# A change to a kernel

A Trainium2 kernel in raw Bass. Each change is traced through the code before it is run; then its result is given, and at the end why.

## The inputs

The reference program's inputs, by name, type and shape:

~~~text
x: float32 [8, 512, 512]
ctx_1024: float32 [8, 512, 512]
g_xattn: float32 [2]
g_ffn: float32 [2]
L0_xattn_W_Q: float32 [512, 512]
L0_xattn_b_Q: float32 [512]
L0_xattn_W_K: float32 [512, 512]
L0_xattn_b_K: float32 [512]
L0_xattn_W_V: float32 [512, 512]
L0_xattn_b_V: float32 [512]
L0_xattn_W_O: float32 [512, 512]
L0_xattn_b_O: float32 [512]
L0_ffn_w_gate: float32 [2048, 512]
L0_ffn_w_up: float32 [2048, 512]
L0_ffn_w_down: float32 [512, 2048]
L1_ffn_weight: float32 [512, 512]
L1_ffn_bias: float32 [512]
L1_ffn_delta_w: float32 [512, 16]
L1_ffn_delta_act: float32 [1]
~~~

## The kernel

This version passes the check below. Parts that the changes do not touch are left out, as marked.

~~~python
import concourse.bass as bass
import concourse.mybir as mybir
from contextlib import ExitStack
F32, F32R, BF16 = mybir.dt.float32, mybir.dt.float32r, mybir.dt.bfloat16
ALU = mybir.AluOpType
ACT = mybir.ActivationFunctionType
AX = mybir.AxisListType
P = 128
EPS = 1e-5
ROUND = 12582912.0
class Clock:
    def __init__(self, period, batches):
# ... lines 13 to 17 left out
        for n, (time, rank, name, args) in enumerate(self.steps):
# ... lines 19 to 21 left out
    def unrolled(self, engine, window, late={}):
        order = self.order(late)
        shifts = [shift for shift, _, _ in order]
        for it in range(-max(shifts), self.batches - min(shifts)):
# ... lines 26 to 28 left out
    def run(self, engine, window, late={}):
# ... lines 30 to 38 left out
        for it in range(-max(shifts), lo):
# ... lines 40 to 43 left out
        for it in range(hi, self.batches - min(shifts)):
            emit(it)
def run_joined(engine, first, then, join, scale, between=None):
# ... lines 47 to 52 left out
        for shift, name, args in order:
# ... lines 54 to 61 left out
    for it in range(-max(shifts), lo):
# ... lines 63 to 70 left out
    for _, step, it, shift, name, args in sorted(joined, key=lambda entry: entry[0]):
# ... lines 72 to 77 left out
    for it in range(hi2, ck2.batches - min(shifts2)):
        emit(ck2, order2, window2, it)
PASSED = {}
def wait_count(engine, sem, it, shift, per_batch, count, unit=1):
    offset = (shift * per_batch + count) * unit
    value = it * (per_batch * unit) + offset
    if isinstance(it, int):
        if value <= 0:
            return
    else:
        assert (1 + shift) * per_batch + count > 0
    window, reached = PASSED.get((id(engine), id(sem)), (None, 0))
    if window is it and reached >= offset:
        return
    PASSED[id(engine), id(sem)] = (it, offset)
    engine.wait_ge(sem, value)
def sync_wait(sp, held, *args):
    wait_count(sp, *args)
    sp.sem_inc(held, 1)
def clear_semaphores(nc):
    used = sorted(nc.released_uncleared_semaphores)
    first, last = used[0], used[-1]
    assert len(set(used)) == last - first + 1
    with nc.Block() as block:
        @block.sync
        def _(sp):
            sp.sem_clear(range(first, last + 1))
class Turns:
# ... lines 106 to 109 left out
    def bank(self, *key):
        return self.banks[self.turn[key] % len(self.banks)]
    def wait_free(self, engine, it, *key):
# ... lines 113 to 121 left out
def attention_phase(nc, NB, keep0, keep1, x, ctx_in, w_q, b_q, w_k, b_k, w_v, b_v, spill, attn_t, ctx_t, ffn_w, w_o, b_o, weight, delta_w,
                    delta_act, g_xattn, g_ffn, w1_code, code_t):
    S, D = x.shape[1], x.shape[2]
    DH = 32
    T, C, G, J = S // P, D // P, D // P, P // DH
    SCALE = float(DH) ** -0.5
    HI, LO = 0, 1
    Q, K = 0, 1
    STAGE = 4
# ... lines 131 to 147 left out
    ident = k1("ident", [P, P])
# ... lines 149 to 154 left out
    wbuf = k0("wbuf", [P, 3, C, 2, D], F32R)
    place["wo"] = here()
    wo = k0("wo", [P, C, 2, D], F32R)
    place["part"] = here()
    part = k0("part", [P, 2, 2, S], F32R)
    coef = k0("coef", [P, 3])
    wcode = nc.alloc_sbuf_tensor_at("wcode", [P, 3 * CH, 16, P], BF16, offset=place["wbuf"])[:]
    bo = nc.alloc_sbuf_tensor_at("bo", [P, D], F32, offset=place["part"])[:]
# ... lines 163 to 166 left out
    with ExitStack() as ctx:
        def sb(name, shape, dt):
            return ctx.enter_context(nc.sbuf_tensor("a_" + name, shape, dt))
        def pb(name):
            return ctx.enter_context(nc.psum_tensor("a_" + name, [P, 512], F32))
        def sem(name):
            return ctx.enter_context(nc.semaphore("a_" + name))
        w = {n: wbuf[:, i] for i, n in enumerate("qkv")}
# ... lines 175 to 180 stand in the diff
        stack = sb("stack", [P, G, 2, J, S], F32R)
        v = sb("v", [P, T, D], F32)
        probs = sb("probs", [P, T, J, S], F32)
        acc = sb("acc", [P, J, S], F32)
# ... lines 185 to 202 left out
        wmag = probs[:, T - 1].rearrange("p j s -> p (j s)")
        def unit(k):
            per = wsrc[k // CH].shape[1] // CH
            return per, wsrc[k // CH][:, k % CH * per:(k % CH + 1) * per, :]
        work = [pb("work0"), pb("work1")]
# ... lines 208 to 217 stand in the diff
        qk_full, qk_hi, qk_lo = sem("qk_full"), sem("qk_hi"), sem("qk_lo")
        v_full, v_done = sem("v_full"), sem("v_done")
        mt_full, mt_done = sem("mt_full"), sem("mt_done")
# ... lines 221 to 225 left out
        held = sem("held")
# ... lines 227 to 235 left out
        stacked = [[sem(f"stacked{g}_{n}") for n in "qk"] for g in range(G)]
# ... lines 237 to 243 left out
        at = dict(load=(-860, -850, -740, -730), ln1=(-827, -822, -667, -662), norm=(-796, -786, -636, -626), tload=6, spill=20, act_norm=3, act_turn=4, dve_turn=8,
                  act_qk=6, dve_qk=11, act_v=8, dve_max=5, act_exp=5, mt=-46, mrow=8, act_mt=3, acc=12, pv=7, den=28,
                  recip=34, recip_step=16, norm_out=98, bias=108, store=118, pool_ln=9)
# ... lines 247 to 307 left out
        def read_out(pe, it, shift, who):
# ... lines 309 to 312 left out
            elif kind == "qk":
                wait_count(pe, qk_hi, it, shift, 2 * G, 2 * n + who[2] + 1)
                wait_count(pe, qk_lo, it, shift, 2 * G, 2 * n + who[2] + 1)
# ... lines 316 to 318 left out
        for shift, name, args in ck.order():
            if name == "t":
                users.append((shift, ("t", args[0])))
            elif name in ("qk", "v") and args[-1] == 0:
# ... lines 323 to 329 stand in the diff
                def load_biases():
                    for n, src in enumerate((b_q, b_k, b_v)):
                        sp.dma_start(brow[n * G:(n + 1) * G, :], src.rearrange("(g p) -> g p", p=P)).then_inc(bias_loaded, 16)
                def load_small():
                    sp.dma_start(gates[:, 0], g_xattn.partition_broadcast(P)).then_inc(small_loaded, 16)
# ... lines 335 to 355 stand in the diff
                                .then_inc(q_loaded, 16)
                    elif name == "ctstore":
                        n, = args
                        sync_wait(sp, held, t_lo, it, shift, 2 * T, 2 * T)
                        sync_wait(sp, held, t_hi, it, shift, 2 * T, 2 * T)
                        half = slice(n * C // 2, (n + 1) * C // 2)
                        sp.dma_start(ctx_t[bass.ds(b, 1)].rearrange("o p (c n) -> (o p) c n", c=C)[:, half],
                                     ct[:, half].rearrange("p c h s -> p c (h s)").bitcast(F32)).then_inc(ct_stored, 16)
                    elif name == "spill":
                        g, side = args
                        sync_wait(sp, held, qk_lo, it, shift, 2 * G, 2 * g + side + 1)
                        sync_wait(sp, held, stacked[g][side], it, shift, 1, 0, 48)
                        sp.dma_start(spill[g, side].rearrange("h p s -> p h s"), part[:, side].bitcast(F32))\
                            .then_inc(spilled[side], 16)
                    elif name == "fill":
                        g, side = args
                        sync_wait(sp, held, spilled[side], it, shift, G, g + 1, 16)
                        sync_wait(sp, held, s_full, it, shift, G * T * J, (g - G + 1) * T * J)
                        for n, h in enumerate((HI, LO, HI) if side == Q else (HI, HI, LO)):
                            sp.dma_start(stack[DH * n:DH * (n + 1), g, side].bitcast(F32),
                                         spill[g, side, h].rearrange("(j r) s -> r j s", j=J))\
                                .then_inc(stacked[g][side], 16)
                    elif name == "mrow":
                        g, = args
                        sync_wait(sp, held, mt_done, it, shift, G, g + 1)
                        sp.dma_start(stack[96:97, g, Q].bitcast(F32), mrow[:, g % 2, :].bitcast(F32))\
                            .then_inc(mrow_put[g % 2], 16)
                    elif name == "store":
                        g, = args
                        sync_wait(sp, held, biased, it, shift, G, g + 1)
                        sp.dma_start(attn_t[bass.ds(b, 1), g], attn[:, g % 2, :]).then_inc(stored[g % 2], 16)
                    elif name == "uload":
# ... lines 388 to 392 left out
                        if SUM_FIRST <= n < SUM_FIRST + UNITS and args[1] == "sum":
# ... lines 394 to 396 left out
                            per, src = unit(k)
                            sp.dma_start(wsum[:].rearrange("p (o i) -> p o i", o=per), src).then_inc(s_loaded, 16)
                        if n in CODE_IN and args[1] == "code":
# ... lines 400 to 404 left out
                            per, src = unit(k)
                            sp.dma_start(wsum[:].rearrange("p (o i) -> p o i", o=per), src).then_inc(u_loaded, 16)
# ... lines 407 to 422 left out
                    elif name == "boload" and b == NB - 1:
                        sp.wait_ge(spilled[Q], 16 * G * NB)
                        sp.wait_ge(spilled[K], 16 * G * NB)
# ... lines 426 to 434 left out
            def _(pe):
                pe.wait_ge(pool_consts, 2)
                pe.wait_ge(consts, 1)
                def turn_biases():
                    pe.wait_ge(bias_loaded, 48)
                    nc.tensor.transpose(den[:, 0:3 * G], brow[:], ident[0:3 * G, 0:3 * G]).then_inc(bias_turned, 1)
                def add_up(k):
                    for j in range(J):
                        last = nc.tensor.matmul(den[DH * j:DH * (j + 1), :], ones[:], probs[:, k, j, :], start=k == 0, stop=k == T - 1)
                    return last
                def window(it, shift, name, args):
                    if name == "t":
                        i, = args
                        if isinstance(it, int) and it + shift == 0 and i == T - 1:
                            turn_biases()
                        if i < T:
                            wait_count(pe, ln_done, it, shift, T, i + 1)
                        else:
# ... lines 453 to 467 stand in the diff
                            wait_count(pe, t_lo, it, shift, 2 * T, n)
                            turns.wait_free(pe, it, "qk", g, side)
                        src = xt if side == Q else ct
                        for n, (a, m) in enumerate(PASSES):
                            last = nc.tensor.matmul(turns.bank("qk", g, side)[:], w["qk"[side]][:, c, a, g * P:(g + 1) * P],
                                                    src[:, c, m, :], start=c == 0 and n == 0, stop=c == C - 1 and n == 2)
                        if c == C - 1:
                            last.then_inc(qk_full, 1)
                    elif name == "v":
# ... lines 477 to 483 stand in the diff
                            turns.wait_free(pe, it, "v", i)
                        for n, (a, m) in enumerate(PASSES):
                            last = nc.tensor.matmul(turns.bank("v", i)[:], ct[:, c, a, i * P:(i + 1) * P], w["v"][:, c, m, :],
# ... lines 487 to 489 left out
                    elif name == "max":
                        g, i = args
                        j, t = i // T, i % T
                        if i == 0:
                            wait_count(pe, stacked[g][Q], it, shift, 1, 1, 48)
                            wait_count(pe, stacked[g][K], it, shift, 1, 1, 48)
                        wait_count(pe, mx_done, it, shift, G * T * J, g * T * J + i - 1)
                        nc.tensor.matmul(mx[i % 2][:], stack[0:96, g, Q, j, t * P:(t + 1) * P], stack[0:96, g, K, j, :],
                                         start=True, stop=True).then_inc(mx_full, 1)
                    elif name == "mt":
# ... lines 500 to 502 left out
                        nc.tensor.transpose(den[0:J * T, 0:P], negmax[:, g % 2].rearrange("p j t -> p (j t)"), ident[:])\
                            .then_inc(mt_full, 1)
                    elif name == "score":
                        g, i = args
                        k, j = i // J, i % J
                        if i == 0:
                            if isinstance(it, int) and it + shift == 0 and g == 0:
# ... lines 510 to 512 left out
                        nc.tensor.matmul(sc[i % 2][:], stack[0:97, g, K, j, k * P:(k + 1) * P], stack[0:97, g, Q, j, :],
                                         start=True, stop=True).then_inc(s_full, 1)
                    elif name in ("pv", "pv_last"):
# ... lines 516 to 529 left out
                        for j in range(J):
                            h = g * J + j
                            last = nc.tensor.matmul(pvb[DH * j:DH * (j + 1), :], v[:, k, h * DH:(h + 1) * DH], probs[:, k, j, :],
                                                    start=k == 0, stop=k == T - 1)
                        last.then_inc(pv_full, 1)
                    elif name == "den":
# ... lines 536 to 548 left out
                            pe.wait_ge(w_step, 1)
                        for j in range(J):
                            last = nc.tensor.matmul(den[DH * j:DH * (j + 1), :], ones[:], acc[:, j, :], start=True, stop=True)
                        last.then_inc(den_full, 1)
# ... lines 553 to 561 stand in the diff
                    nc.scalar.activation(cact[:, 0:1], cact[:, 0:1], ACT.Tanh, scale=BETA).then_inc(tanh_done, 1)
                    nc.scalar.activation(cw, cw, ACT.Tanh, scale=BETA).then_inc(tanh_done, 1)
                    act.wait_ge(tanh_done, 2)
                    nc.scalar.activation(cact[:, 1:2], cact[:, 0:1], ACT.Exp, scale=RANGE * LN2).then_inc(exp2_done, 1)
                    nc.scalar.activation(cw, cw, ACT.Exp, scale=RANGE * LN2).then_inc(exp2_done, 1)
                def put_biases():
                    act.wait_ge(bias_turned, 1)
                    nc.scalar.activation(bias[:].rearrange("p n g -> p (n g)"), den[:, 0:3 * G], ACT.Copy).then_inc(bias_done, 1)
                    act.wait_ge(bias_done, 1)
                def window(it, shift, name, args):
                    if name == "t":
# ... lines 573 to 576 left out
                        if i == T:
                            wait_count(act, qk_full, it, shift, 2 * G, 0)
                            wait_count(act, v_full, it, shift, T, 0)
                            wait_count(act, ct_stored, it, shift, 2, 0, 16)
# ... lines 581 to 597 stand in the diff
                        wait_count(act, ln_rstd, it, shift, T, i + 1)
# ... lines 599 to 606 stand in the diff
                        wait_count(act, pv_full, it, shift, G * T, i + 1 - T)
                        nc.scalar.activation(v[:, i, :], turns.bank("v", i)[:], ACT.Copy).then_inc(v_done, 1)
                    elif name == "mt":
# ... lines 610 to 612 left out
                        nc.scalar.activation(mrow[:, g % 2, :], den[0:J * T, 0:P], ACT.Copy).then_inc(mt_done, 1)
                    elif name == "score":
# ... lines 615 to 622 left out
                        nc.scalar.activation(probs[:, k, j, :], sc[i % 2][:], ACT.Exp, scale=SCALE).then_inc(exp_done, 1)
                    elif name == "bias":
                        g, = args
                        wait_count(act, attn_done, it, shift, G, g + 1)
                        nc.scalar.activation(attn[:, g % 2, :], attn[:, g % 2, :], ACT.Identity,
                                             bias=bias[:, 2, g:g + 1]).then_inc(biased, 1)
# ... lines 629 to 635 left out
                    elif name == "uround" and (it + shift) * G + args[0] in CODE_IN:
# ... lines 637 to 643 left out
                        nc.scalar.activation(half, half, ACT.Copy, scale=scale_w[:, k // CH:k // CH + 1], bias=ROUND).then_inc(u_round, 1)
                    elif name == "wohigh" and it + shift == NB - 1:
# ... lines 646 to 648 left out
                        nc.scalar.activation(wo[:, :, HI, :], wsum[:].rearrange("p (c e) -> p c e", c=C), ACT.Copy).then_inc(wo_hi, 1)
                ck.unrolled(act, window, dict(score=at["act_exp"], t=at["act_turn"], qk=at["act_qk"], v=at["act_v"], norm=at["act_norm"], mt=at["act_mt"]))
            @block.vector
            def _(dve):
# ... lines 653 to 656 left out
                def quantise(n):
                    c, step = (n - 6) // 6, n if n < 6 else 6 + (n - 6) % 6
                    u, m = wsum[:], wmag
                    if n >= 6:
                        u, m = u[:, c * D:(c + 1) * D], m[:, c * D:(c + 1) * D]
# ... lines 662 to 682 left out
                        ins = nc.vector.tensor_tensor(u, u, m, ALU.add)
                    elif step == 10:
                        ins = nc.vector.tensor_tensor(u, u, m, ALU.subtract)
# ... lines 686 to 695 stand in the diff
                        stage_wait(dve, it, shift, i)
                        wait_count(dve, ln_mv, it, shift, T, i - T + 1)
                        nc.vector.bn_stats(stats[:, i, :], stage[:, i, :]).then_inc(ln_stats, 1)
                        wait_count(dve, ln_stats, it, shift, T, i + 1)
                        wait_count(dve, ln_nmean, it, shift, T, i - T + 1)
# ... lines 701 to 708 stand in the diff
                        wait_count(dve, t_hi, it, shift, 2 * T, i + 1)
# ... lines 710 to 727 stand in the diff
                            for n in range(3, 6):
                                quantise(n)
                    elif name == "max":
                        g, i = args
# ... lines 732 to 752 left out
                    elif name == "wscale" and it + shift == 3:
# ... lines 754 to 757 left out
                        nc.vector.tensor_scalar(mean_w[:], wtot[:], 1.0 / (N * D), EPS, ALU.mult, ALU.max).then_inc(w_step, 1)
# ... lines 759 to 767 left out
                    elif name == "uclip" and (it + shift) * G + args[0] in CODE_IN:
                        g, h = args
                        k = CODE_IN[(it + shift) * G + g]
                        half = slice(h * 1024, (h + 1) * 1024)
# ... lines 772 to 774 left out
                        nc.vector.tensor_scalar(codes[:, 2 * h:2 * h + 2], wsum[:, half].rearrange("p (a n) -> p a n", a=2), ROUND, 1.0, ALU.subtract, ALU.min).then_inc(u_clip, 1)
# ... lines 776 to 779 left out
                    elif name == "wolow" and it + shift == NB - 1:
                        dve.wait_ge(wo_hi, 1)
                        nc.vector.tensor_tensor(wo[:, :, LO, :], wsum[:].rearrange("p (c e) -> p c e", c=C), wo[:, :, HI, :].bitcast(F32),
                                                ALU.subtract).then_inc(wo_lo, 1)
# ... lines 784 to 787 left out
                ck.unrolled(dve, window, dict(max=at["dve_max"], t=at["dve_turn"], qk=at["dve_qk"]))
            @block.gpsimd
            def _(pool):
                nc.gpsimd.memset(ident[:], 0.0).then_inc(pool_consts, 1)
                pool.wait_ge(pool_consts, 1)
                nc.gpsimd.affine_select(out=ident[:], in_=ident[:], compare_op=ALU.not_equal, fill=1.0, base=0,
                                        pattern=[[-1, P]], channel_multiplier=1).then_inc(pool_consts, 1)
                pool.wait_ge(pool_consts, 2)
                pool.wait_ge(consts, 1)
                def ones_row():
# ... lines 798 to 804 stand in the diff
                    if name == "ln1":
                        i, = args
                        wait_count(pool, ln_mv, it, shift, T, i + 1)
# ... lines 808 to 817 left out
                        if isinstance(it, int) and it + shift == 0 and i == T - 1:
                            ones_row()
                    elif name == "acc" and not (it + shift == NB - 1 and args[0] == G - 1):
# ... lines 821 to 826 left out
                        nc.gpsimd.tensor_tensor(acc[:, j], probs[:, 0, j] if k == 1 else acc[:, j], probs[:, k, j], ALU.add)\
                            .then_inc(acc_done, 1)
                ck.unrolled(pool, window, dict(ln1=at["pool_ln"]))
    return dict(wo=wo, wo_at=place["wo"], wcode_at=place["wbuf"], free_at=place["part"] + 4 * D, wcode=wcode, bo=bo, coef=coef, gates=gates, cact=cact, ident=ident, eps=eps, mhalf=mhalf, minus=minus)
def ffn_steps(nc, ctx, NB, banks, weights, x, attn_t, x_out, ln_out):
    S, D = x.shape[1], x.shape[2]
# ... lines 833 to 836 left out
    T, C, M = S // P, D // P, N // 512
    R = N // P
    assert wcode.shape[1] == 3 * M
    HI, LO = 0, 1
# ... lines 841 to 844 left out
    def sb(name, shape, dt):
        place[name] = -(-nc.sbuf_base // 32) * 32
        return ctx.enter_context(nc.sbuf_tensor("b_" + name, shape, dt))
    def sem(name):
        return ctx.enter_context(nc.semaphore("b_" + name))
    held = sem("held")
# ... lines 851 to 892 left out
    W = 100
# ... lines 894 to 907 left out
    def sync(sp):
        def window(it, shift, name, args):
            t = args[0]
            b = it + shift
            if name == "load":
                sync_wait(sp, held, x1_done, it, shift, T, t - X4 + 1)
                sp.dma_start(xin[:, t % X4, :], x[bass.ds(b, 1), t * P:(t + 1) * P, :]).then_inc(x_loaded[t % X4], 16)
                sync_wait(sp, held, a_lo, it, shift, T, t - 1)
                sync_wait(sp, held, a_hi, it, shift, T, t - 1)
                sp.dma_start(araw[:, t % 2], attn_t[bass.ds(b, 1), :, :, t * P:(t + 1) * P]
                             .rearrange("o c p s -> (o p) c s")).then_inc(a_loaded[t % 2], 16)
            elif name == "xturn":
                sync_wait(sp, held, xcode_done, it, shift, T, t + 1)
                sync_wait(sp, held, gu_full, it, shift, T * M, (t - 1) * M)
                sp.dma_start_transpose(xq[:, t % 2], xcode[:, t % 2, :]).then_inc(xq_put[t % 2], 16)
            elif name == "hturn":
                sync_wait(sp, held, hcode_done, it, shift, T, t + 1)
                sync_wait(sp, held, d_full, it, shift, T, t - 1)
                sp.dma_start_transpose(hq[:, t % 2], hcode[:, t % 2, :]).then_inc(hq_put[t % 2], 16)
            elif name == "store":
                sync_wait(sp, held, x2_done, it, shift, T, t + 1)
                sp.dma_start(x_out[bass.ds(b, 1), t * P:(t + 1) * P, :], xo[:, t % 2, :]).then_inc(stored[t % 2], 16)
            elif name == "nstore":
                sync_wait(sp, held, n_done, it, shift, T, T)
                sync_wait(sp, held, n_rstd, it, shift, T, T)
# ... lines 933 to 970 left out
    def scalar(act):
        def window(it, shift, name, args):
            t = args[0]
            if name == "split":
                wait_count(act, a_loaded[t % 2], it, shift, T // 2, t // 2 + 1, 16)
                wait_count(act, o_full, it, shift, T, t - 1)
                nc.scalar.activation(apart[:, t % 2, HI], araw[:, t % 2], ACT.Copy).then_inc(a_hi, 1)
            elif name == "norm":
# ... lines 979 to 981 left out
                nc.scalar.activation(xn[:, t % 2, :], x1[:, t % X4, :], ACT.Identity, scale=rstd[:],
                                     bias=nbias[:]).then_inc(ln_done, 1)
            elif name == "quant":
                wait_count(act, scaled, it, shift, T, t + 1)
                nc.scalar.activation(xn[:, t % 2, :], xn[:, t % 2, :], ACT.Copy, scale=tok[:, t % X4, 3:4],
                                     bias=ROUND).then_inc(xq_ready, 1)
            elif name == "xcode":
                wait_count(act, xq_ready, it, shift, T, t + 1)
                wait_count(act, xq_put[t % 2], it, shift, T // 2, t // 2, 16)
                nc.scalar.activation(xcode[:, t % 2, :], xn[:, t % 2, :], ACT.Copy, bias=-ROUND).then_inc(xcode_done, 1)
# ... lines 992 to 999 left out
            elif name == "hquant":
                wait_count(act, h_step, it, shift, T * 5, t * 5 + 4)
                nc.scalar.activation(hid[:, t % 2, :], hid[:, t % 2, :], ACT.Copy, scale=htok[:, t % 2, 3:4],
                                     bias=ROUND).then_inc(hq_ready, 1)
        return ck, window, dict(gu=at["sig"], norm=at["act_norm"], quant=at["act_quant"], hquant=at["act_hquant"])
    def vector(dve):
        def window(it, shift, name, args):
# ... lines 1007 to 1013 left out
            elif name == "ln1":
# ... lines 1015 to 1020 left out
                dve.sem_inc(held, 1)
# ... lines 1022 to 1066 left out
            elif name == "hcode":
                wait_count(dve, hq_ready, it, shift, T, t + 1)
                wait_count(dve, hq_put[t % 2], it, shift, T // 2, t // 2, 16)
                nc.vector.tensor_scalar(hcode[:, t % 2, :], hid[:, t % 2, :], ROUND, None, ALU.subtract).then_inc(hcode_done, 1)
# ... lines 1071 to 1077 left out
            elif name == "ln2":
# ... lines 1079 to 1084 left out
                dve.sem_inc(held, 1)
                nc.vector.bn_aggr(mv2[:], stats2[:]).then_inc(n_mv, 1)
        return ck, window, dict(o=at["x1"], hid=at["hid"], down=at["x2"])
    def gpsimd(pool):
        def window(it, shift, name, args):
            t = args[0]
            if name == "split":
# ... lines 1092 to 1095 left out
                nc.gpsimd.tensor_tensor(apart[:, t % 2, LO], araw[:, t % 2], apart[:, t % 2, HI].bitcast(F32),
                                        ALU.subtract).then_inc(a_lo, 1)
# ... lines 1098 to 1123 left out
    last = NB * T
    def o_read(engine):
        engine.wait_ge(x1_done, last)
    def o_ended(engine):
        engine.wait_ge(o_full, last)
    def gu_read(engine):
        engine.wait_ge(sig_done, last * M)
        engine.wait_ge(hid_done, last * M)
    def gu_ended(engine):
        engine.wait_ge(gu_full, last * M)
    def a_read(engine):
        engine.wait_ge(a_hi, last)
        engine.wait_ge(a_lo, last)
    def d_read(engine):
        engine.wait_ge(x2_done, last)
    def put(engine, b, t):
        engine.wait_ge(stored[t % 2], 16 * ((b * T + t) // 2 + 1))
    def norm_put(engine, b):
        engine.wait_ge(n_stored, 16 * (b + 1))
# ... lines 1143 to 1145 left out
def final_steps(nc, ctx, NB, banks, weights, ffn, x, ctx_in, ctx_t, ln_in, w1_code, bias_in, x_out):
    S, D = x.shape[1], x.shape[2]
    cact, gates, ident, eps, mhalf, minus = (weights[n] for n in ("cact", "gates", "ident", "eps", "mhalf", "minus"))
    T, C = S // P, D // P
# ... lines 1150 to 1153 left out
    HI, LO = 0, 1
# ... lines 1155 to 1159 left out
    def sb(name, shape, dt):
        return ctx.enter_context(nc.sbuf_tensor("c_" + name, shape, dt))
    def sem(name):
        return ctx.enter_context(nc.semaphore("c_" + name))
    held = sem("held")
# ... lines 1165 to 1178 left out
    probs = over("probs", [P, R2, S], F32, weights["free_at"])
# ... lines 1180 to 1219 left out
    W = 100
# ... lines 1221 to 1225 left out
    for t in range(TT):
        base = W * t
        h, k = t // T, t % T
        first = W * T * h
# ... lines 1230 to 1248 left out
    turns = Turns(bank_t, [(shift, (name, *args)) for shift, name, args in ck.order()
                               if name in ("xturn", "pturn")], NB // PAIR, read_out)
    def sync(sp):
        def window(it, shift, name, args):
# ... lines 1253 to 1255 left out
            if name == "cload":
                sync_wait(sp, held, cn_hi, it, shift, TT, t - CR + 1)
                sync_wait(sp, held, cn_lo, it, shift, TT, t - CR + 1)
                sp.dma_start(craw[:, t % CR, :], ctx_in[bass.ds(b, 1), rows, :]).then_inc(c_loaded[t % CR], 16)
            elif name == "ctload":
# ... lines 1261 to 1263 left out
                sync_wait(sp, held, s_full, it, shift, TT, t + T - TT)
                sp.dma_start(ct[h][:].rearrange("p c h s -> p (c h s)").bitcast(F32), ctx_t[bass.ds(b, 1)].rearrange("o p n -> (o p) n"))\
                    .then_inc(ct_loaded[h], 16)
                sync_wait(sp, held, xn_done, it, shift, TT, t + T - TT)
# ... lines 1268 to 1272 left out
            elif name == "xload":
                sync_wait(sp, held, out_done, it, shift, TT, t - XR + 1)
                if isinstance(it, int) and it + shift < NB // PAIR - 1:
                    ffn["put"](sp, b, t % T)
                sp.dma_start(xr[:, t % XR, :], x[bass.ds(b, 1), rows, :]).then_inc(x_loaded[t % XR], 16)
# ... lines 1278 to 1282 left out
            elif name == "yturn":
                sync_wait(sp, held, y_done, it, shift, TT, t + 1)
                sync_wait(sp, held, yt_done, it, shift, TT, t - 1)
# ... lines 1286 to 1288 left out
            elif name == "store":
                sync_wait(sp, held, out_done, it, shift, TT, t + 1)
                sp.dma_start(x_out[bass.ds(b, 1), rows, :], xo[:, t % R2, :]).then_inc(stored[t % R2], 16)
# ... lines 1292 to 1295 left out
    def tensor(pe):
        def turn(name, it, t, src, signal):
            turns.wait_free(pe, it, name, t)
# ... lines 1299 to 1302 left out
            last.then_inc(signal, 1)
# ... lines 1304 to 1312 left out
        def window(it, shift, name, args):
# ... lines 1314 to 1321 left out
            elif name == "score":
                first = isinstance(it, int) and it + shift == 0
# ... lines 1324 to 1363 left out
    def scalar(act):
        def split(name, it, t):
            return turns.bank(name, t)[:].rearrange("p (c s) -> p c s", c=C)
        def window(it, shift, name, args):
# ... lines 1368 to 1376 left out
            elif name == "norm" and args[1] == 0:
# ... lines 1378 to 1381 left out
                nc.scalar.activation(xn[:, t % R2, :], xr[:, t % XR, :], ACT.Identity, scale=norm1[:, h, k, 0:1],
                                     bias=norm1[:, h, k, 1:2]).then_inc(xn_done, 1)
            elif name == "norm":
# ... lines 1385 to 1389 left out
                nc.scalar.activation(y[:, t % R2, :], xr[:, t % XR, :], ACT.Identity, scale=rstd[:],
                                     bias=nbias[:]).then_inc(ln_done, 1)
# ... lines 1392 to 1550 left out
def ffn_and_final_phases(nc, NB, banks, weights, x, attn_t, x_mid, ln_mid, ctx_in, ctx_t, w1_code, bias_in, x_out):
    JOIN, SCALE = 3165, 0.64
    with ExitStack() as ctx:
        first, ffn, _ = ffn_steps(nc, ctx, NB, banks, weights, x, attn_t, x_mid, ln_mid)
        then, finish, _ = final_steps(nc, ctx, NB, banks, weights, ffn, x_mid, ctx_in, ctx_t, ln_mid, w1_code, bias_in, x_out)
        with nc.Block() as block:
            @block.sync
            def _(sp):
# ... lines 1559 to 1561 left out
            def _(pe):
                run_joined(pe, first["tensor"](pe), then["tensor"](pe), JOIN, SCALE)
            @block.scalar
            def _(act):
                run_joined(act, first["scalar"](act), then["scalar"](act), JOIN, SCALE)
            @block.vector
            def _(dve):
                run_joined(dve, first["vector"](dve), then["vector"](dve), JOIN, SCALE)
            @block.gpsimd
            def _(pool):
                run_joined(pool, first["gpsimd"](pool), then["gpsimd"](pool), JOIN, SCALE)
def build_program(nc, x, ctx_in, g_xattn, g_ffn, w_q, b_q, w_k, b_k, w_v, b_v, w_o, b_o, w_gate, w_up, w_down,
                  w1, bias1, delta_w, delta_act, out):
    NB, S, D = x.shape
    spill = nc.dram_tensor("spill", [4, 2, 2, P, S], F32, kind="Internal").ap()
    attn_t = nc.dram_tensor("attn_t", [NB, D // P, P, S], F32, kind="Internal").ap()
    ctx_t = nc.dram_tensor("ctx_t", [NB, P, D // P * 2 * S], F32, kind="Internal").ap()
    ln_mid = nc.dram_tensor("ln_mid", [NB, P, S // P * 2], F32, kind="Internal").ap()
    x_mid = nc.dram_tensor("x_mid", [NB, S, D], F32, kind="Internal").ap()
    code_t = nc.dram_tensor("code_t", [12, P, 2048], BF16, kind="Internal").ap()
    w1_code = nc.dram_tensor("w1_code", [P, D // P, D], F32, kind="Internal").ap()
    with ExitStack() as keep1:
        with ExitStack() as keep0:
# ... lines 1585 to 1587 left out
            with ExitStack() as psum:
                banks = [psum.enter_context(nc.psum_tensor(f"bank{n}", [P, 512], F32)) for n in range(8)]
# ... lines 1590 to 1600 left out
    arrays, args = {}, []
# ... lines 1602 to 1612 left out
~~~

## The check

Each version is built for the chip and then run in the instruction-level simulator with its race detector on. The run must end, and the outputs must be finite and agree with the reference within bounds. A version can fail by a data race, a semaphore race, a deadlock, NaN or inf, wrong values, a read of memory that it has not written, or a refusal by the build. The simulator fills memory that was never written with NaN and refuses most reads of bytes that still belong to an earlier tile.

## Change 1, to the kernel above

~~~diff
--- before.py
+++ after.py
@@ -175,6 +175,10 @@
         bias = sb("bias", [P, 3, G], F32)
         xt = sb("xt", [P, C, 2, S], F32R)
         ct = wo
+        def staged(n, cols):
+            return probs[:, n].rearrange("p a b -> p (a b)").rearrange("p (c e) -> p c e", c=C)[:, :, cols]
+        def pieces(n, h, cols):
+            return w["qkv"[n]][:, :, h, cols], staged(n, cols)
         stage = sb("stage", [P, STAGE, D], F32)
         place["wsum"] = here()
         wsum = sb("wsum", [P, 2048], F32)
@@ -208,10 +212,10 @@
         mx = [pb("mx0"), pb("mx1")]
         sc = [pb("sc0"), pb("sc1")]
         pvb, den = pb("pvb"), pb("den")
-        w_loaded, w_hi, w_lo = [sem(f"w_loaded_{n}") for n in "qkv"], sem("w_hi"), sem("w_lo")
+        w_loaded, w_first, w_hi, w_lo = [sem(f"w_loaded_{n}") for n in "qkv"], [sem(f"w_first_{n}") for n in "qk"], sem("w_hi"), sem("w_lo")
         wv_lo, bias_turned, bias_done, ln_nmean = sem("wv_lo"), sem("bias_turned"), sem("bias_done"), sem("ln_nmean")
         consts, bias_loaded, pool_consts = sem("consts"), sem("bias_loaded"), sem("pool_consts")
-        loaded = [sem(f"loaded{i}") for i in range(STAGE)]
+        loaded, ctx_first = [sem(f"loaded{i}") for i in range(STAGE)], [sem(f"ctx_first{i}") for i in range(T)]
         ln_stats, ln_mv, ln_eps, ln_rstd, ln_bias, ln_done = (sem(n) for n in ("ln_stats", "ln_mv", "ln_eps", "ln_rstd", "ln_bias",
                                                                                 "ln_done"))
         t_full, t_hi, t_lo = sem("t_full"), sem("t_hi"), sem("t_lo")
@@ -323,7 +327,11 @@
                 users.append((shift, (name, *args[:-1])))
         turns = Turns(work, users, NB, read_out)
         def stage_wait(engine, it, shift, i):
-            wait_count(engine, loaded[i % STAGE], it, shift, 2 * T // STAGE, i // STAGE + 1, 16)
+            b = it + shift
+            if b == 0 and i >= T:
+                engine.wait_ge(ctx_first[i - T], 16)
+            else:
+                engine.wait_ge(loaded[i % STAGE], 16 * (2 * b + i // T + (b == 0)))
         with nc.Block() as block:
             @block.sync
             def _(sp):
@@ -335,21 +343,26 @@
                     sp.dma_start(gates[:, 1], g_ffn.partition_broadcast(P)).then_inc(small_loaded, 16)
                     sp.dma_start(cact[:, 0:1], delta_act.partition_broadcast(P)).then_inc(small_loaded, 16)
                     sp.dma_start(cw.rearrange("p (o n) -> p o n", o=C), delta_w.rearrange("(o p) n -> p o n", p=P)).then_inc(small_loaded, 16)
-                def load_weight(n, src):
-                    sp.dma_start(probs[:, n], src.rearrange("(c p) e -> p c e", p=P)).then_inc(w_loaded[n], 16)
+                def load_weight(n, src, cols=slice(0, D), signal=None):
+                    sp.dma_start(staged(n, cols), src.rearrange("(c p) e -> p c e", p=P)[:, :, cols]).then_inc(signal or w_loaded[n], 16)
                 def window(it, shift, name, args):
                     b = it + shift
                     if name == "load":
                         i, = args
-                        sync_wait(sp, held, t_full, it, shift, 2 * T, i - STAGE + 1)
+                        to = stage[:, i % STAGE, :]
+                        if b == 0 and i >= T:
+                            to = acc[:, i - T, :]
+                        else:
+                            sync_wait(sp, held, t_full, it, shift, 2 * T, i - STAGE + 1)
                         src = x if i < T else ctx_in
-                        sp.dma_start(stage[:, i % STAGE, :], src[bass.ds(b, 1), (i % T) * P:(i % T + 1) * P, :])\
-                            .then_inc(loaded[i % STAGE], 16)
-                        if isinstance(it, int) and b == 0 and i == T - 1:
-                            load_weight(0, w_q)
+                        sp.dma_start(to, src[bass.ds(b, 1), (i % T) * P:(i % T + 1) * P, :])                            .then_inc(ctx_first[i - T] if b == 0 and i >= T else loaded[i % STAGE], 16)
+                        if b == 0 and i == T - 1:
+                            load_weight(0, w_q, slice(0, P), w_first[0])
                             load_biases()
-                            load_weight(1, w_k)
-                        if isinstance(it, int) and b == 0 and i == 2 * T - 1:
+                        if b == 0 and i == 2 * T - 1:
+                            load_weight(1, w_k, slice(0, P), w_first[1])
+                            load_weight(0, w_q, slice(P, D))
+                            load_weight(1, w_k, slice(P, D))
                             load_weight(2, w_v)
                             load_small()
                             sp.dma_start(wsum[:].rearrange("p (c e) -> p c e", c=C), weight.rearrange("(c p) e -> p c e", p=P))\
@@ -453,15 +466,16 @@
                             stage_wait(pe, it, shift, i)
                         turns.wait_free(pe, it, "t", i)
                         for c in range(C):
-                            last = nc.tensor.transpose(turns.bank("t", i)[:, c * P:(c + 1) * P],
-                                                       stage[:, i % STAGE, c * P:(c + 1) * P], ident[:])
+                            tile = acc[:, i - T] if it + shift == 0 and i >= T else stage[:, i % STAGE]
+                            last = nc.tensor.transpose(turns.bank("t", i)[:, c * P:(c + 1) * P], tile[:, c * P:(c + 1) * P], ident[:])
                         last.then_inc(t_full, 1)
                     elif name == "qk":
                         g, side, c = args
                         if c == 0:
-                            if isinstance(it, int) and it + shift == 0 and g == 0:
-                                pe.wait_ge(w_hi, side + 1)
-                                pe.wait_ge(w_lo, side + 1)
+                            if it + shift == 0 and g <= 1:
+                                pe.wait_ge(w_hi, 2 * g + side + 1)
+                                pe.wait_ge(w_lo, 2 * g + side + 1)
+                            if it + shift == 0 and g == 0:
                                 pe.wait_ge(bias_done, 1)
                             n = T if side == Q else 2 * T
                             wait_count(pe, t_hi, it, shift, 2 * T, n)
@@ -477,7 +491,7 @@
                         i, c = args
                         if c == 0:
                             if isinstance(it, int) and it + shift == 0 and i == 0:
-                                pe.wait_ge(w_hi, 3)
+                                pe.wait_ge(w_hi, 5)
                                 pe.wait_ge(wv_lo, 1)
                             wait_count(pe, t_hi, it, shift, 2 * T, T + i + 1)
                             wait_count(pe, t_lo, it, shift, 2 * T, T + i + 1)
@@ -553,9 +567,13 @@
                 ck.unrolled(pe, window)
             @block.scalar
             def _(act):
-                def split_weight(n):
-                    act.wait_ge(w_loaded[n], 16)
-                    nc.scalar.activation(w["qkv"[n]][:, :, HI, :], probs[:, n], ACT.Copy).then_inc(w_hi, 1)
+                def split_weight(n, first):
+                    cols = slice(0, P) if first else slice(P, D)
+                    if n == 2:
+                        cols = slice(0, D)
+                    act.wait_ge(w_first[n] if first else w_loaded[n], 16)
+                    to, at_n = pieces(n, HI, cols)
+                    nc.scalar.activation(to, at_n, ACT.Copy).then_inc(w_hi, 1)
                 def small_tables():
                     act.wait_ge(small_loaded, 64)
                     nc.scalar.activation(gates[:], gates[:], ACT.Tanh).then_inc(gated, 1)
@@ -581,17 +599,23 @@
                         wait_count(act, t_full, it, shift, 2 * T, i + 1)
                         nc.scalar.activation(dst[:, :, HI, (i % T) * P:(i % T + 1) * P],
                                              turns.bank("t", i)[:].rearrange("p (c s) -> p c s", c=C), ACT.Copy).then_inc(t_hi, 1)
-                        if isinstance(it, int) and it + shift == 0 and i == T - 1:
+                        if it + shift == 0 and i == 1:
+                            split_weight(0, True)
+                        if it + shift == 0 and i == T - 1:
                             put_biases()
-                            split_weight(1)
+                        if it + shift == 0 and i == 2 * T - 2:
+                            split_weight(1, True)
+                        if it + shift == 0 and i == 2 * T - 1:
+                            split_weight(0, False)
                     elif name == "qk" and args[2] == C - 1:
                         g, side, _ = args
                         wait_count(act, qk_full, it, shift, 2 * G, 2 * g + side + 1)
                         wait_count(act, spilled[side], it, shift, G, g, 16)
                         nc.scalar.activation(part[:, side, HI, :], turns.bank("qk", g, side)[:], ACT.Identity,
                                              bias=bias[:, side, g:g + 1]).then_inc(qk_hi, 1)
-                        if isinstance(it, int) and it + shift == 0 and g == 0 and side == K:
-                            split_weight(2)
+                        if it + shift == 0 and g == 0 and side == K:
+                            split_weight(1, False)
+                            split_weight(2, False)
                             small_tables()
                     elif name == "norm":
                         i, = args
@@ -599,8 +623,6 @@
                         wait_count(act, ln_bias, it, shift, T, i + 1)
                         nc.scalar.activation(stage[:, i, :], stage[:, i, :], ACT.Identity, scale=rstd[:, i:i + 1],
                                              bias=nbias[:, i:i + 1]).then_inc(ln_done, 1)
-                        if isinstance(it, int) and it + shift == 0 and i == T - 2:
-                            split_weight(0)
                     elif name == "v" and args[1] == C - 1:
                         i, _ = args
                         wait_count(act, v_full, it, shift, T, i + 1)
@@ -686,10 +708,11 @@
                     else:
                         ins = nc.vector.tensor_tensor(blocks(u), blocks(u), spread(e2[:, c * NBL:(c + 1) * NBL], NBL), ALU.mult)
                     ins.then_inc(q_step, 1)
-                def split_weight(n):
-                    dve.wait_ge(w_hi, n + 1)
-                    nc.vector.tensor_tensor(w["qkv"[n]][:, :, LO, :], probs[:, n], w["qkv"[n]][:, :, HI, :].bitcast(F32),
-                                            ALU.subtract).then_inc(w_lo, 1)
+                def split_weight(n, first):
+                    dve.wait_ge(w_hi, n + 1 if first else n + 3)
+                    cols = slice(0, P) if first else slice(P, D)
+                    (to, at_n), (high, _) = pieces(n, LO, cols), pieces(n, HI, cols)
+                    nc.vector.tensor_tensor(to, at_n, high.bitcast(F32), ALU.subtract).then_inc(w_lo, 1)
                 def window(it, shift, name, args):
                     if name == "ln1":
                         i, = args
@@ -701,8 +724,6 @@
                         wait_count(dve, ln_eps, it, shift, T, i - T + 1)
                         dve.sem_inc(held, 1)
                         nc.vector.bn_aggr(mv[:, i, :], stats[:, i, :]).then_inc(ln_mv, 1)
-                        if isinstance(it, int) and it + shift == 0 and i == T - 1:
-                            split_weight(0)
                     elif name == "t":
                         i, = args
                         dst = xt if i < T else ct
@@ -710,18 +731,25 @@
                         at = slice((i % T) * P, (i % T + 1) * P)
                         nc.vector.tensor_tensor(dst[:, :, LO, at], turns.bank("t", i)[:].rearrange("p (c s) -> p c s", c=C),
                                                 dst[:, :, HI, at].bitcast(F32), ALU.subtract).then_inc(t_lo, 1)
-                        if isinstance(it, int) and it + shift == 0 and i == T - 1:
-                            split_weight(1)
+                        if it + shift == 0 and i == 1:
+                            split_weight(0, True)
+                        if it + shift == 0 and i == 2 * T - 2:
+                            split_weight(1, True)
+                        if it + shift == 0 and i == 2 * T - 1:
+                            split_weight(0, False)
+                    elif name == "qk" and args[2] == C - 1:
+                        g, side, _ = args
+                        if it + shift == 0 and g == 0 and side == Q:
                             dve.wait_ge(bias_done, 1)
-                        if it + shift == 0 and i == 2 * T - 1:
+                        wait_count(dve, qk_hi, it, shift, 2 * G, 2 * g + side + 1)
+                        nc.vector.scalar_tensor_tensor(part[:, side, LO, :], turns.bank("qk", g, side)[:], bias[:, side, g:g + 1],
+                                                       part[:, side, HI, :].bitcast(F32), ALU.add, ALU.subtract).then_inc(qk_lo, 1)
+                        if it + shift == 0 and (g, side) == (0, K):
+                            split_weight(1, False)
+                        if it + shift == 0 and (g, side) == (0, K):
                             dve.wait_ge(q_loaded, 16)
                             for n in range(3):
                                 quantise(n)
-                    elif name == "qk" and args[2] == C - 1:
-                        g, side, _ = args
-                        wait_count(dve, qk_hi, it, shift, 2 * G, 2 * g + side + 1)
-                        nc.vector.scalar_tensor_tensor(part[:, side, LO, :], turns.bank("qk", g, side)[:], bias[:, side, g:g + 1],
-                                                       part[:, side, HI, :].bitcast(F32), ALU.add, ALU.subtract).then_inc(qk_lo, 1)
                         if it + shift == 0 and (g, side) == (1, Q):
                             dve.wait_ge(exp2_done, 2)
                             dve.wait_ge(gated, 1)
@@ -798,7 +826,7 @@
                     pool.wait_ge(ln_bias, T)
                     nc.gpsimd.memset(stack[96:97, :, K].bitcast(F32), 1.0).then_inc(pool_consts, 1)
                     pool.wait_ge(pool_consts, 3)
-                    pool.wait_ge(w_hi, 3)
+                    pool.wait_ge(w_hi, 5)
                     nc.gpsimd.tensor_tensor(w["v"][:, :, LO, :], probs[:, 2], w["v"][:, :, HI, :].bitcast(F32),
                                             ALU.subtract).then_inc(wv_lo, 1)
                 def window(it, shift, name, args):
~~~

### Trace

1. Hunks in order.
 - Helpers `staged` and `pieces`: column views of `probs[:, n]` and of `w`.
 - New semaphores `w_first_q`, `w_first_k` and `ctx_first0..3`.
 - `stage_wait`: absolute values instead of `wait_count`.
 - SP: batch 0 context tiles go to `acc[:, i - T, :]`; w_q and w_k load as columns 0:128 and 128:512; issue order changes.
 - PE: transposes read `acc` in batch 0; `w_hi`/`w_lo` waits for g 0 and 1; v waits `w_hi` 5.
 - ACT: five splits, four of them at new places.
 - DVE: four splits, `bias_done` wait moved to qk, `quantise(0..2)` moved to qk (0, K).
 - Pool: `w_hi` 3 becomes 5.

2. Shapes. `probs[:, n]` is [P, J, S], and the old load put [P, C, D] there, so J*S = C*D. The stage tile [P, D] feeds a 512-column bank with C blocks; `wsum` is 2048 = C*D, so D = 512, C = 4. J = 128/32 = 4, so S = 512 and T = 4. `staged(n, cols)` gives [128, 4, 128], [128, 4, 384] or, for v, [128, 4, 512], the same shape as `w["qkv"[n]][:, :, h, cols]`. `acc[:, i - T, :]` for i = 4..7 is indices 0..3 of J = 4, 512 fp32 each. All in bounds and legal: ACT and DVE read and write SBUF, and the PE reads SBUF fp32 as it did from `stage`.

3. Does `loaded` reach the waited values? Batch 0 raises `loaded[i]` once, to 16, by x. The wait is 16*(0+0+1) = 16. Batch 1 x: 32 against 16*2. Batch 1 context: 48 against 16*3. Batch 2 x: 64 against 16*4. The last batch follows the same line. Context in batch 0 uses `ctx_first[i - T]` at 16, one DMA each. Counts match exactly.

4. Can a reload of a stage slot overtake a reader, or can two increments of one semaphore meet a wait? Batch 1, i = 0 waits `t_full` ≥ 8 + 0 - 3 = 5. Slot 0 was last read by transpose 0, `t_full` = 1, so 5 is more than enough. Slot 3 waits 8. Batch 1, i = 4 waits 9, which is x tile 0 of batch 1 transposed. That transpose waited `ln_done`, which follows DVE's statistics read and its `loaded` wait. The 48 cannot arrive early. Closed by the `sync_wait(... t_full ...)` in the else branch.

5. Are the batch 0 context DMAs into `acc` free of conflicts? The load has no wait, and nothing printed writes `acc` earlier. Pool writes `acc` from `probs`, which ACT fills after `s_full`. Score matmuls for group 0 need stacked q and k, hence `t_hi`/`t_lo` of all eight tiles, hence the PE transposes that read `acc`. The write is ordered behind the reads. Lines 185 to 202, where some other small tensor is placed, are left out; `acc` itself is an own `sb` allocation.

6. SP order and weights. After x tile 3: w_q columns 0:128 raise `w_first[0]`; biases follow. After context tile 7: w_k first, then w_q rest on `w_loaded[0]`, w_k rest on `w_loaded[1]`, w_v on `w_loaded[2]`. Each semaphore gets one DMA of 16 and each wait is 16, so no two DMAs share a count. The w_q rest load writes columns 128:512 of `probs[:, 0]` while ACT may read columns 0:128; bytes are disjoint. The same holds for PE reading w columns 0:128 while ACT and DVE write 128:512.

7. `w_hi` values. ACT order: t 1 → q first (1); t 6 → k first (2); t 7 → q rest (3); after qk (0, K) → k rest (4), v (5). DVE waits n+1 for first pieces: 1, 2. It waits n+3 for the rest: 3, 4. Each matches its piece. `w_lo` on DVE is raised in the order q first, k first, q rest, k rest: 1, 2, 3, 4. PE waits 2g+side+1: (0,Q) 1, (0,K) 2, (1,Q) 3, (1,K) 4. Groups 2 and 3 read columns covered by 3 and 4. v waits `w_hi` 5 and `wv_lo`; Pool waits 5 before reading the v HI half. One producer engine per semaphore, and its queue is strict FIFO as the Trainium skill states for ScalarE and VectorE, so a count names a piece.

8. Can a new wait close a cycle? DVE at t 1 waits `w_hi` 1, set by ACT right after its t 1; DVE's t 1 already waited `t_hi` 2 from that same point. ACT's split waits only `w_first[0]`, whose SP issue follows x load 3, unwaited in batch 0. At t 6, ACT waits `w_first[1]`, issued after load 7, also unwaited. Could an SP step before load 7 need something behind ACT's t 6? A batch 1 x load there would need `t_full` 5 to 8. The old load 7 stood there too, so `t_full` 8 could not precede it, since transpose 7 needs load 7. `t_full` 7 is transpose 6, issued before the split at t 6 matters to the PE. No cycle.

9. PE (1, K) waits `w_lo` 4, raised after DVE's qk (0, K). That DVE step needs `qk_full` 2 and `qk_hi` 2, both earlier than PE (1, K), and ACT then waits only `w_loaded[1]`. `bias_done` comes from ACT at t 3, before its qk. PE at (0, Q) waits it as before. No cycle in the printed lines; the exact step times (lines 247 to 307) are left out.

10. Does exp overwrite `probs[:, 1]` while DVE still reads it in `split_weight(1, False)`, now late? DVE executes that after qk (0, K). ACT writes `probs[:, 1]` on score i = 4..7 of group 0. The score needs the row from `mt`, which needs `negmax` from DVE's max steps. Max (0, 0) needs stacked K, hence `qk_lo` 2, so max must stand after qk (0, K) in DVE's queue, and the split stands immediately behind that step. The split precedes `mx_done`. Ordered. `probs[:, 0]` is read earlier still, and the ACT reads stand before the `w_hi` increments that DVE's splits wait for. `probs[:, 2]` for Pool keeps its old place: the v split is still after qk (0, K) on ACT, with `w_hi` 5 naming it. Lines 615 to 622, which may wait there, are left out.

11. `bias` read on DVE: the first use is qk (0, Q), and the `bias_done` wait stands just before it. `quantise(0..2)` moves to (0, K), still before `quantise(3..5)` at (1, Q). It uses `wsum`, not the staged slots 0..2. Steps 0..2 still precede the max steps.

12. Dropped `isinstance` tests: the printed engine calls use `ck.unrolled`, where `it` is an integer. SP's call is left out, but its `b == NB - 1` test stands without a guard. Six more semaphores are allocated in sequence, keeping the contiguous range for the clear.

13. Weighing: no count disagrees and no printed access lacks an order. The riskiest new access is the early context DMA into `acc`, closed by the chain from Pool's add through exp and score to `t_full`. Next is the late DVE read of `probs[:, 1]`, closed by max standing behind it. Remaining doubt lies in left-out waits on `w_hi` or `w_lo`. The forecast is a pass.

Verdict before the run: it passes the check (chance of passing: 83 in 100).

### Result

The version passed the check. It also gave the right result on a Trainium2 chip.

## Why change 1 passed

A near version failed with a semaphore race:

~~~text
SemaphoreRace: SP (I-67) increments semaphore 114:a_loaded0 from 16 to 32 and is not ordered after DVE (I-8366)'s wait for it >= 16, which can be met by SP (I-56) (incremented it to 16) and also by this update: on hardware the wait may pass after either.
~~~

From that version to this one (the hunks that bear on the fault; 4 others are left out):

~~~diff
--- before.py
+++ after.py
@@ -216,5 +216,5 @@
         wv_lo, bias_turned, bias_done, ln_nmean = sem("wv_lo"), sem("bias_turned"), sem("bias_done"), sem("ln_nmean")
         consts, bias_loaded, pool_consts = sem("consts"), sem("bias_loaded"), sem("pool_consts")
-        loaded = [sem(f"loaded{i}") for i in range(STAGE)]
+        loaded, ctx_first = [sem(f"loaded{i}") for i in range(STAGE)], [sem(f"ctx_first{i}") for i in range(T)]
         ln_stats, ln_mv, ln_eps, ln_rstd, ln_bias, ln_done = (sem(n) for n in ("ln_stats", "ln_mv", "ln_eps", "ln_rstd", "ln_bias",
                                                                                 "ln_done"))
@@ -328,5 +328,9 @@
         turns = Turns(work, users, NB, read_out)
         def stage_wait(engine, it, shift, i):
-            wait_count(engine, loaded[i % STAGE], it, shift, 2 * T // STAGE, i // STAGE + 1, 16)
+            b = it + shift
+            if b == 0 and i >= T:
+                engine.wait_ge(ctx_first[i - T], 16)
+            else:
+                engine.wait_ge(loaded[i % STAGE], 16 * (2 * b + i // T + (b == 0)))
         with nc.Block() as block:
             @block.sync
@@ -352,5 +356,5 @@
                             sync_wait(sp, held, t_full, it, shift, 2 * T, i - STAGE + 1)
                         src = x if i < T else ctx_in
-                        sp.dma_start(to, src[bass.ds(b, 1), (i % T) * P:(i % T + 1) * P, :]).then_inc(loaded[i % STAGE], 16)
+                        sp.dma_start(to, src[bass.ds(b, 1), (i % T) * P:(i % T + 1) * P, :])                            .then_inc(ctx_first[i - T] if b == 0 and i >= T else loaded[i % STAGE], 16)
                         if b == 0 and i == T - 1:
                             load_weight(0, w_q, slice(0, P), w_first[0])
~~~

The easiest place to break is the completion count. In batch 0 the context loads skip `sync_wait(sp, held, t_full, ...)` because they write `acc[:, i - T, :]`, so nothing orders context tile 0's load behind DVE's read of x tile 0. The near version still signalled that load on `loaded[i % STAGE]`. Its message names `a_loaded0` going from 16 to 32 under SP I-67, unordered after DVE I-8366's wait for 16. These are likely context tile 0's load and the statistics wait for x tile 0, with SP I-56 as x tile 0's load.

The line that keeps this right is `.then_inc(ctx_first[i - T] if b == 0 and i >= T else loaded[i % STAGE], 16)`, matched by `engine.wait_ge(ctx_first[i - T], 16)`. Each `ctx_first` semaphore gets one increment. `loaded[0]` next rises in batch 1, behind `t_full` ≥ 8 - 3 = 5. That covers transpose 0, which waited for `ln_done` and so for DVE's statistics. The shifted count `2 * b + i // T + (b == 0)` gives 1, then 2 and 3 in batch 1.

The deciding rule comes from the message: an increment that a wait does not count but that could also meet it must be ordered after that wait or after the increments that the wait counted. The Trainium skill's DMA page supports it, since two DMAs in flight on one semaphore can fill a count early. In the kernel before the change, the load waited on `t_full` ≥ 1.

The trace in hindsight. The forecast was right. Steps 3 and 4 decided it: one DMA per `ctx_first` semaphore, `loaded` counts of 16, 32, 48 and 64, and reloads behind `t_full`. The trace never said that the unwaited context load would race on a shared `loaded`, and step 13 ranked the bytes in `acc` as the main risk instead. Steps 5, 9, 10 and 12 rested partly on left-out lines: tensor placement, step times, the score waits and SP's call. The pass settles those doubts for the simulator, and the correct result on the chip shows no harm in that run.

To carry over. When a change gives a DMA its own buffer and drops its buffer-free wait, check whether that wait also kept its increment behind earlier waits on the same semaphore. If so, and nothing else orders the increment after those waits or after the increments they counted, give the load its own semaphore and recount the later values of the old one.
